# A change to a kernel

A Trainium2 kernel in raw Bass. Each change is traced through the code before it is run; then its result is given, and at the end why.

## The inputs

The reference program's inputs, by name, type and shape:

~~~text
x: float32 [1250, 512]
src: int32 [21250]
dst: int32 [21250]
edge_attr_128: float32 [21250, 128]
edge_attr_64: float32 [21250, 64]
L0_gnn_W_e: float32 [64, 512]
L0_gnn_b_e: float32 [512]
L0_gnn_W1: float32 [512, 1024]
L0_gnn_b1: float32 [1024]
L0_gnn_g1: float32 [1024]
L0_gnn_beta1: float32 [1024]
L0_gnn_W2: float32 [1024, 512]
L0_gnn_b2: float32 [512]
L0_gnn_g2: float32 [512]
L0_gnn_beta2: float32 [512]
L0_gnn_eps: float32 []
L1_gnn_W1: float32 [512, 640]
L1_gnn_b1: float32 [512]
L1_gnn_W2: float32 [512, 512]
L1_gnn_b2: float32 [512]
L1_gnn_W_ih: float32 [1536, 512]
L1_gnn_W_hh: float32 [1536, 512]
L1_gnn_b_ih: float32 [1536]
L1_gnn_b_hh: float32 [1536]
L1_gnn_gamma: float32 [512]
L1_gnn_beta: float32 [512]
L1_gnn_run_mean: float32 [512]
L1_gnn_run_var: float32 [512]
~~~

## The kernel

This version passes the check below. Parts that the changes do not touch are left out, as marked.

~~~python
from contextlib import ExitStack
import concourse.bass as bass
from concourse import mybir
F32 = mybir.dt.float32
F32R = mybir.dt.float32r
I32 = mybir.dt.int32
ALU = mybir.AluOpType
ACT = mybir.ActivationFunctionType
P = 128
N, E, D = 1250, 21250, 512
ED0, ED1 = 64, 128
H0 = 2 * D
EPS = 1e-5
KD = D // P
KH = H0 // P
GROUP = 12
TILES = -(-E // P)
GROUPS = -(-TILES // GROUP)
CHUNK = 4
CHUNKS = -(-TILES // CHUNK)
STEPS = -(-TILES // 2)
BLOCKS = -(-N // P)
RAW, ADD_BANKS, PLACE_BANKS, MSG, HOT, RING = 14, 2, 3, 6, 3, 3
SUM_LAG = 2
TURN_X = 3
BE_HI, BE_LO, WITH_BE = 64, 96, 97
COPY_AFTER, TURN_AFTER, ADD_AFTER = 0, 1, 1
FIN = 4
XB = 2
XQ = BLOCKS // XB
NODE_CHUNKS = [(0, 4 * P), (4 * P, 3 * P), (7 * P, N - 7 * P)]
COLS = {}
# ... lines 33 to 36 left out
NCOLS = sum(w for _, w in COLS.values())
KB = 1024
def rows_in(block):
    return min(P, N - block * P)
def blocks_of(q):
    at, w = NODE_CHUNKS[q]
    return range(at // P, -(-(at + w) // P))
def gnn_program(nc, x, src, dst, attr0, attr1, W_e, b_e, W1, W2, V1h, V1e, v_b1, V2, v_b2, Wg, cols, out):
    with ExitStack() as ctx:
        base = -(-nc.sbuf_base // 64) * 64
        A0 = base + 10 * KB + KB // 2
        B0 = A0 + 64 * KB
        def at(name, shape, dt, offset):
            return nc.alloc_sbuf_tensor_at(name, shape, dt, offset=offset)
        def sem(name):
            return ctx.enter_context(nc.semaphore(name))
        def psum(name, shape):
            return ctx.enter_context(nc.psum_tensor(name, shape, F32))
        small = [base]
        def keep(name, width, dt=F32, parts=P):
            t = at(name, [parts, width], dt, small[0])
            small[0] += -(-width * 4 // 64) * 64
            assert small[0] <= A0, name
            return t
        src_sb = keep("src_sb", TILES, I32)
        dst_i = keep("dst_i", TILES, I32)
        dst_f = keep("dst_f", TILES)
        in_window = keep("in_window", TILES)
        dst_left = keep("dst_left", TILES)
        iota_f = keep("iota_f", P)
        ident = keep("ident", P)
        ones = keep("ones", P)
        ones_r = keep("ones_r", 2, F32R)
        col = keep("col", NCOLS)
        stats = keep("stats", 2 * 18)
        moments = keep("moments", 2 * 4)
        minus_half = keep("minus_half", KD)
        one_eps = keep("one_eps", 1)
        gate_bias = keep("gate_bias", 2 * KD)
        bn_scale = keep("bn_scale", KD)
        bn_bias = keep("bn_bias", KD)
        base_sb = keep("base_sb", GROUPS)
        base_i = keep("base_i", GROUPS, I32)
        left_n = keep("left_n", 4)
        any_left = keep("any_left", 1, I32)
# ... lines 82 to 85 left out
        def vec(name, k=0):
            return col[:, COLS[name][0] + k:COLS[name][0] + k + 1]
# ... lines 88 to 144 left out
                for q, ((_, w), offset) in enumerate(zip(NODE_CHUNKS, (B0 + 32 * KB, A0 + 52 * KB, A0 + 58 * KB)))]
        Wg_raw = at("Wg_raw", [P, 2 * KD * 3 * P], F32, A0 + 20 * KB)
        Wg_hi = [at("Wg_hi0", [P, 2, KD, 3, P], F32R, B0 + 20 * KB), at("Wg_hi1", [P, 2, KD, 3, P], F32R, B0 + 8 * KB)]
        Wg_lo = [at("Wg_lo0", [P, 2, KD, 3, P], F32R, B0 + 116 * KB), at("Wg_lo1", [P, 2, KD, 3, P], F32R, B0 + 80 * KB)]
        Wh_raw = at("Wh_raw", [P, KD * 3 * P], F32, B0 + 122 * KB)
        g_r = at("g_r", [P, 2, 512], F32, B0)
        g_z = at("g_z", [P, 2, 512], F32, B0 + 4 * KB)
        g_n = at("g_n", [P, 512], F32, B0 + 112 * KB)
        g_d = at("g_d", [P, 512], F32, B0 + 114 * KB)
        bn_t = at("bn_t", [P, KD, N], F32, B0 + 92 * KB)
        g_h = at("g_h", [P, 512], F32, A0)
        g_b = at("g_b", [P, 512], F32, A0 + 2 * KB)
        fin = at("fin", [P, FIN, D], F32, A0 + 20 * KB)
        assert B0 + 128 * KB + 4 * N <= nc.sbuf_usable_end
        table_dram = nc.dram_tensor("table_dram", [N, D], F32).ap()
        tables = [x, table_dram]
        banks = psum("banks", [P, 8, 512])
        bank = [banks[:, b, :] for b in range(8)]
        sum_bank = bank[4:6]
# ... lines 164 to 166 left out
        last_bank = [bank[b] for b in (5, 4, 6, 7, 0, 1, 2, 3, 0, 1)]
# ... lines 168 to 178 left out
        var_ready, rstd_ready, bn_ready = map(sem, ("var_ready", "rstd_ready", "bn_ready"))
# ... lines 180 to 183 left out
        wh_in, wh_split = map(sem, ("wh_in", "wh_split"))
        degree_added = sem("degree_added")
        back_turned, back_added, x1_ready, x1_turned, x1_high, x1_low = map(
            sem, ("back_turned", "back_added", "x1_ready", "x1_turned", "x1_high", "x1_low"))
        table_mm, table_ready = map(sem, ("table_mm", "table_ready"))
        table_out = [sem(f"table_out{i}") for i in range(2)]
        m_mm, m_high, m_low = map(sem, ("m_mm", "m_high", "m_low"))
        gate_mm, r_done, z_done, n_in, n_done, gru_done = map(
            sem, ("gate_mm", "r_done", "z_done", "n_in", "n_done", "gru_done"))
        fin_turned, fin_bias, fin_ready = map(sem, ("fin_turned", "fin_bias", "fin_ready"))
        fin_out = [sem(f"fin_out{i}") for i in range(FIN)]
        gate_bias_ready = sem("gate_bias_ready")
        dve_step = sem("dve_step")
        (add_mm, added, relued, low, hot_ready, summed, window_copied, window_turned, window_added,
         attr_high, attr_split) = ([sem(f"{n}{L}") for L in range(2)] for n in (
             "add_mm", "added", "relued", "low", "hot_ready", "summed", "window_copied", "window_turned",
             "window_added", "attr_high", "attr_split"))
        placed, primed = ([sem(f"{n}{L}") for L in range(2)] for n in ("placed", "primed"))
        gathered = [sem(f"gathered{i}") for i in range(RAW)]
# ... lines 203 to 209 left out
        def wait(engine, semaphore, value):
            if not isinstance(value, int) or value > 0:
                engine.wait_ge(semaphore, value)
        def wait_gathered(engine, L, t):
            before = L * len(range(t % RAW, TILES, RAW))
            engine.wait_ge(gathered[t % RAW], (before + t // RAW + 1) * 16)
        def odd(t):
            return t % 2 == 1
        def rows_of(L, t):
            slot = t % RAW
            return raw[L][slot * 2 // RAW][:, slot % (RAW // 2), :]
        def whole(L, t):
            return L == 0 and t % 4 == 3
        def lows(L, tiles):
            return len([t for t in range(tiles) if not whole(L, t)])
        def step_tiles(j):
            return range(2 * j, min(TILES, 2 * j + 2))
        def edge_bank(t):
            i = t // 2
            return place_bank[i % PLACE_BANKS] if odd(t) else add_bank[i % ADD_BANKS]
        def last_step(g):
            return (min(TILES, (g + 1) * GROUP) - 1) // 2
        def chunk_tiles(c):
            return range(c * CHUNK, min(TILES, (c + 1) * CHUNK))
        def chunk_done(c):
            return chunk_tiles(c).stop
        def feature_major(b):
            return b[:, :].rearrange("p (k n) -> p k n", k=KD)
        block = ctx.enter_context(nc.Block())
        @block.sync
        def _(sp):
            def load_chunk(L, c):
                parts = attr_parts[L]
                wait(sp, attr_split[L], c - RING + 1)
                for h in range(P // parts):
                    sp.dma_start(attr[L][h * parts:(h + 1) * parts, c % RING, :],
                                 attr_dram[L][:, c * CHUNK * P:(c + 1) * CHUNK * P]
                                 ).then_inc(attr_in[L][c % RING], 16)
            def load_leftover_attr(L):
                sp.wait_ge(flag_ready, 1)
                left = sp.value_load(left_value, min_val=0, max_val=1)
                with sp.If(left > 0):
                    with sp.Fori(0, TILES) as t:
                        sp.wait_ge(lf_free[L], t + 1)
                        sp.dma_start(attr[L][0:attr_parts[L], 0, 0:P],
                                     attr_dram[L][:, bass.ds(t * P, P)]).then_inc(lf_attr_in[L], 16)
                    sp.wait_ge(agg_done[L], 1)
# ... lines 257 to 296 left out
                    sp.dma_start(V2_raw[:, k, :], V2[k * P:(k + 1) * P, :]).then_inc(v2_in, 16)
            load_leftover_attr(1)
            sp.wait_ge(agg_done[1], 1)
            for m in range(KD):
                if m:
                    sp.wait_ge(wg_split, m)
                part = slice(0, (1 if m == 0 else 2) * KD * 3 * P)
                sp.dma_start(Wg_raw[:, part], Wg[m][:, part]).then_inc(wg_in, 16)
            for b in range(BLOCKS):
                sp.wait_ge(fin_ready, b + 1)
                sp.dma_start(out[b * P:b * P + rows_in(b), :], fin[0:rows_in(b), b % FIN, :]
                             ).then_inc(fin_out[b % FIN], 16)
            for i in range(FIN):
                sp.wait_ge(fin_out[i], 16 * len(range(i, BLOCKS, FIN)))
        @block.gpsimd
        def _(pool):
            def in_register(name, value):
                pool.reg_mov(counts[name], pool.to_reg(value))
                return counts[name]
            counts = {name: pool.alloc_register(f"count_{name}") for name in ("one", "other")}
            def wait_table(L):
                if L == 0:
                    pool.wait_ge(src_in, 16)
                else:
                    for i in range(2):
                        pool.wait_ge(table_out[i], 16 * (BLOCKS // 2))
            def gather(L, t):
                if L == 1:
                    wait_table(1)
                elif t == 2:
                    pool.wait_ge(attr_in[0][0], 32)
                if t >= RAW and odd(t):
                    pool.wait_ge(placed[L], (t - RAW) // 2 + 1)
                elif t >= RAW:
                    pool.wait_ge(low[L], lows(L, t - RAW + 1))
                pool.indirect_dma_start(rows_of(L, t), None, tables[L],
                                        bass.IndirectOffsetOnAxis(ap=src_sb[:, t:t + 1], axis=0)
                                        ).then_inc(gathered[t % RAW], 16)
            def gather_leftover(L):
                pool.wait_ge(flag_ready, 1)
                left = pool.value_load(left_value, min_val=0, max_val=1)
                with pool.If(left > 0):
                    with pool.Fori(0, TILES) as t:
# ... lines 340 to 344 left out
                        pool.indirect_dma_start(rows_of(L, RAW // 2), None, tables[L],
                                                bass.IndirectOffsetOnAxis(ap=lf_idx[:, :], axis=0)
                                                ).then_inc(lf_gathered[L], 16)
            def rstd(n, slot):
                pool.wait_ge(var_ready, n)
                nc.gpsimd.tensor_tensor(moments[:, slot * 4 + 2:slot * 4 + 3], moments[:, slot * 4 + 1:slot * 4 + 2],
                                        minus_half[:, 0:1], ALU.pow).then_inc(rstd_ready, 1)
            nc.gpsimd.iota(iota_i[:, :], [[1, P]], base=0, channel_multiplier=0).then_inc(pool_consts, 1)
            nc.gpsimd.memset(minus_half[:, :], -0.5).then_inc(pool_consts, 1)
            nc.gpsimd.memset(ones[:, :], 1.0).then_inc(pool_consts, 1)
            nc.gpsimd.memset(ident[:, :], 0.0).then_inc(pool_consts, 1)
            nc.gpsimd.memset(v_b2_hl[:, :].bitcast(F32), 0.0).then_inc(pool_consts, 1)
            pool.wait_ge(pool_consts, 5)
# ... lines 358 to 361 left out
            for L in range(2):
# ... lines 363 to 367 left out
                        n += 1
                        rstd(n, c % 2)
                else:
                    n += 1
                    pool.wait_ge(var_ready, n)
                    nc.gpsimd.tensor_tensor(bn_scale[:, :], bn_scale[:, :], minus_half[:, :],
                                            ALU.pow).then_inc(rstd_ready, 1)
                for b in range(BLOCKS):
                    n += 1
                    rstd(n, b % 2)
                if L == 0:
                    pool.wait_ge(back_turned, BLOCKS)
                    for k in range(KD):
                        nc.gpsimd.memset(agg[1][:, k, :], 0.0).then_inc(agg_zero, 1)
                    nc.gpsimd.memset(deg_r[:, :].bitcast(F32), 0.0).then_inc(agg_zero, 1)
        @block.tensor
        def _(pe):
            def product(acc, terms, start=True, stop=True):
                passes = [(a, b) for a_hi, a_lo, b_hi, b_lo in terms for a, b in ((a_hi, b_hi), (a_hi, b_lo), (a_lo, b_hi))]
                for i, (a, b) in enumerate(passes):
                    mm = nc.tensor.matmul(acc, a, b, start=start and i == 0,
                                          stop=stop and i == len(passes) - 1)
                return mm
            def keep_busy(turns):
                for _ in range(turns):
                    nc.tensor.transpose(bank[3][:, 0:P], ident[:, :], ident[:, :])
            def edge_product(L, t):
# ... lines 395 to 406 left out
                for n, (features, W) in enumerate(passes):
                    mm = nc.tensor.matmul(edge_bank(t), features, W, start=n == 0 and not odd(t),
                                          stop=n == len(passes) - 1, skip_group_check=odd(t))
                mm.then_inc(add_mm[L], 1)
            def prime(L):
                anything = (We_hi[0:1, :], x1_hi[0:1, 0, 0:D])[L]
                for b in place_bank:
                    mm = nc.tensor.matmul(b, ones_row[:, :], anything, start=True, stop=True)
                mm.then_inc(primed[L], 1)
                if L == 0:
                    keep_busy(12)
            def sum_product(L, t):
# ... lines 419 to 434 left out
                if L == 1 and t == chunk_tiles(c).stop - 1:
                    mm = degrees(c)
                mm.then_inc(summed[L], 1)
            def degrees(c):
                tiles = chunk_tiles(c)
                g = tiles.start // GROUP
                if tiles.start % GROUP == 0:
                    wait(pe, degree_added, g)
                for t in tiles:
                    stop = t % GROUP == GROUP - 1 or t == TILES - 1
                    mm = nc.tensor.matmul(degree_bank[0:2, 0:P], ones_r[:, :], hot[1][:, c % HOT, t % CHUNK, :],
                                          start=t % GROUP == 0, stop=stop)
                return mm
            def turn_window(L, g):
                pe.wait_ge(window_copied[L], g + 1)
                for k in range(KD):
                    tr = nc.tensor.transpose(sum_bank[g % 2][:, k * P:(k + 1) * P], sums[L][:, g % 2, k * P:(k + 1) * P],
                                             ident[:, :])
                tr.then_inc(window_turned[L], 1)
            def turn_x(b):
                pe.wait_ge(x_in_done[b // XB], 16)
                if b == 0:
                    pe.wait_ge(base_copied, 1)
                else:
                    pe.wait_ge(agg_start, b)
                for k in range(KD):
                    tr = nc.tensor.transpose(start_bank[:, k * P:(k + 1) * P], x_in[:, b, k * P:(k + 1) * P], ident[:, :])
                tr.then_inc(x_turned, 1)
# ... lines 463 to 481 left out
            def leftover(L):
                pe.wait_ge(flag_ready, 1)
                left = pe.value_load(left_value, min_val=0, max_val=1)
                with pe.If(left > 0):
                    K, W = attr_parts[L], (We_raw, V1e_sb)[L]
# ... lines 487 to 506 left out
            def first_product(L, q, acc, terms, start):
                for k, term in enumerate(terms):
                    pe.wait_ge(agg_low[L], q * KD + k + 1)
                    mm = product(acc, [term], start=start and k == 0, stop=k == len(terms) - 1)
                return mm
# ... lines 512 to 523 left out
                def terms(m, q, chunks):
                    ms, (a, w) = slice(m * P, (m + 1) * P), NODE_CHUNKS[q]
                    return [(W_hi[:, k, ms], W_lo[:, k, ms], X_hi[:, k, a:a + w], X_lo[:, k, a:a + w]) for k in chunks]
# ... lines 527 to 584 left out
            leftover(1)
            def gate(m, q, source, g):
                a, w = NODE_CHUNKS[q]
                X_hi = (m_hi, x1_hi)[source][:, :, a:a + w]
                X_lo = m_lo[q][:, :, :] if source == 0 else x1_lo[:, :, a:a + w]
                return [(Wg_hi[m % 2][:, source, k, g, :], Wg_lo[m % 2][:, source, k, g, :],
                         X_hi[:, k, :], X_lo[:, k, :]) for k in range(KD)]
            pe.wait_ge(low[1], TILES)
            pe.wait_ge(wh_split, 1)
            w = NODE_CHUNKS[0][1]
            product(bank[1][:, 0:w], gate(0, 0, 1, 2)).then_inc(gate_mm, 1)
            product(bank[0][:, 0:w], gate(0, 0, 1, 0), stop=False)
            product(bank[3][:, 0:w], gate(0, 0, 1, 1), stop=False)
            n = 0
            for m in range(KD):
                ms = slice(m * P, (m + 1) * P)
                pe.wait_ge(v2_split, m + 1)
                for q, (a, w) in enumerate(NODE_CHUNKS):
# ... lines 603 to 609 left out
                    mm = first_product(1, q, acc, terms, False) if m == 0 else product(acc, terms, start=False)
                    mm.then_inc(m_mm, 1)
                    n += 1
            def turn_back(blocks):
                for b in blocks:
                    r = rows_in(b)
                    if b >= 8:
                        pe.wait_ge(fin_ready, b - 3)
                    for k in range(KD):
                        tr = nc.tensor.transpose(last_bank[b][0:r, k * P:(k + 1) * P], bn_t[:, k, b * P:b * P + r], ident[:, :])
                    tr.then_inc(fin_turned, 1)
            n = 0
            for m in range(KD):
                pe.wait_ge(wg_split, m + 1)
                for a, w in NODE_CHUNKS:
                    if n >= 2:
                        pe.wait_ge(z_done, n - 1)
                        pe.wait_ge(n_in, n - 1)
                    four = bank[4 * (n % 2):4 * (n % 2) + 4]
# ... lines 629 to 631 left out
                    if n == 3 * KD - 1:
                        pe.wait_ge(fin_ready, 1)
                    if n:
                        product(four[1][:, 0:w], gate(m, q, 1, 2)).then_inc(gate_mm, 1)
                    if n == 3 * KD - 1:
                        pe.wait_ge(fin_ready, 2)
                    if n:
                        product(four[0][:, 0:w], gate(m, q, 1, 0), stop=False)
                    if m == 0:
                        pe.wait_ge(m_low, 3 * (KD - 1) + q + 1)
                    product(four[0][:, 0:w], gate(m, q, 0, 0), start=False).then_inc(gate_mm, 1)
                    if n >= 3 * KD - 2:
                        pe.wait_ge(gru_done, n)
                        turn_back(blocks_of(q - 1))
                    if n == 3 * KD - 1:
                        pe.wait_ge(fin_ready, 3)
                    if n == 1:
                        pe.wait_ge(m_low, 3 * KD)
                    product(four[2][:, 0:w], gate(m, q, 0, 2)).then_inc(gate_mm, 1)
                    if n == 3 * KD - 1:
                        pe.wait_ge(fin_ready, 4)
                    if n:
                        product(four[3][:, 0:w], gate(m, q, 1, 1), stop=False)
                    product(four[3][:, 0:w], gate(m, q, 0, 1), start=False).then_inc(gate_mm, 1)
                    n += 1
            pe.wait_ge(gru_done, n)
            turn_back(blocks_of(2))
        @block.scalar
        def _(act):
            def copy(to, of):
                return nc.scalar.activation(to, of, ACT.Copy)
            def copy_window(L, g):
                act.wait_ge(summed[L], min(TILES, (g + 1) * GROUP))
                if g >= 2:
                    act.wait_ge(window_turned[L], g - 1)
                copy(sums[L][:, g % 2, :], sum_bank[g % 2]).then_inc(window_copied[L], 1)
            def high_features(L, c):
                act.wait_ge(attr_in[L][c % RING], (c // RING + 1) * (32, 16)[L])
                if c >= RING:
                    act.wait_ge(add_mm[L], chunk_done(c - RING))
                copy((attr_hl, attr_hi)[L][:, c % RING, :], attr[L][:, c % RING, :]).then_inc(attr_high[L], 1)
                if L == 0:
                    copy(attr_1[0:ED0, c % RING, :], attr[0][0:ED0, c % RING, :]).then_inc(attr_high[0], 1)
            def place(L, t):
                i = t // 2
                wait_gathered(act, L, t)
                if i == 0:
                    act.wait_ge(primed[L], 1)
                elif i >= PLACE_BANKS:
                    last = t - 2 * PLACE_BANKS
                    if whole(L, last):
                        act.wait_ge(relued[L], last + 1)
                    else:
                        act.wait_ge(low[L], lows(L, last + 1))
                copy(edge_bank(t), rows_of(L, t)).then_inc(placed[L], 1)
            def message_high(L, t):
                if odd(t):
                    act.wait_ge(add_mm[L], t + 1)
                else:
                    act.wait_ge(added[L], t // 2 + 1)
                wait(act, summed[L], t - MSG + 1)
                to = msg_whole if whole(L, t) else msg_hi[L]
                nc.scalar.activation(to[:, t % MSG, :], edge_bank(t) if odd(t) else rows_of(L, t),
                                     ACT.Relu).then_inc(relued[L], 1)
            def start_sums(b):
                r = rows_in(b)
                act.wait_ge(x_turned, b + 1)
                if b == 0:
                    act.wait_ge(eps_ready, 1)
                nc.scalar.activation(agg[0][:, :, b * P:b * P + r], feature_major(start_bank)[:, :, 0:r], ACT.Identity,
                                     scale=one_eps[:, 0:1]).then_inc(agg_start, 1)
# ... lines 703 to 722 left out
            def high_of_sums(L, hi):
                act.wait_ge(agg_done[L], 1)
                for a, w in NODE_CHUNKS:
                    for k in range(KD):
                        copy(hi[:, k, a:a + w], agg[L][:, k, a:a + w]).then_inc(agg_high[L], 1)
# ... lines 728 to 734 left out
            def silu(c):
                act.wait_ge(bn_ready, c + 1)
                to = pre[:, c % 2, :] if c < KH else y_t[:, c - KH, :]
                at4 = 4 * (c % 2)
                for a, w in NODE_CHUNKS if c == KH + KD - 1 else [(0, N)]:
                    nc.scalar.activation(to[:, a:a + w], pre[:, c % 2, a:a + w], ACT.Silu, scale=moments[:, at4 + 2:at4 + 3],
                                         bias=moments[:, at4 + 3:at4 + 4]).then_inc(silu_done, 1)
            n = 0
            for c in range(KH + KD):
                if c == KH:
                    silu(c - 1)
                for q, (a, w) in enumerate(NODE_CHUNKS):
# ... lines 747 to 750 left out
                    nc.scalar.activation(pre[:, c % 2, a:a + w], bank[2 + n % 6][:, 0:w], ACT.Identity,
                                         bias=vec("b1", c) if c < KH else vec("b2", c - KH)).then_inc(mlp_out, 1)
                    n += 1
                    if q == 0 and c not in (0, KH):
# ... lines 755 to 762 left out
            n = 0
            for m in range(KD):
                for a, w in NODE_CHUNKS:
                    act.wait_ge(m_mm, n + 1)
                    copy(m_hi[:, m, a:a + w], bank[4 + n % 3][:, 0:w]).then_inc(m_high, 1)
                    n += 1
            act.wait_ge(gate_bias_ready, 1)
            def last_norm(blocks):
                for b in blocks:
                    r, at4 = rows_in(b), 4 * (b % 2)
                    act.wait_ge(fin_bias, b + 1)
                    if b >= FIN:
                        act.wait_ge(fin_out[b % FIN], 16 * (b // FIN))
                    nc.scalar.activation(fin[0:r, b % FIN, :], last_bank[b][0:r, :], ACT.Identity,
                                         scale=moments[0:r, at4 + 2:at4 + 3],
                                         bias=moments[0:r, at4 + 3:at4 + 4]).then_inc(fin_ready, 1)
            n = 0
            for m in range(KD):
                for a, w in NODE_CHUNKS:
                    four = bank[4 * (n % 2):4 * (n % 2) + 4]
                    act.wait_ge(gate_mm, 4 * n + 2)
                    if n >= 2:
                        act.wait_ge(gru_done, n - 1)
                    nc.scalar.activation(g_r[:, n % 2, 0:w], four[0][:, 0:w], ACT.Sigmoid,
                                         bias=gate_bias[:, m:m + 1]).then_inc(r_done, 1)
                    if n >= 3 * KD - 2:
                        last_norm(blocks_of(n % 3 - 1))
                    act.wait_ge(n_in, n + 1)
                    if n:
                        act.wait_ge(gru_done, n)
                    nc.scalar.activation(g_n[:, 0:w], g_r[:, n % 2, 0:w], ACT.Tanh,
                                         bias=vec("b_ih", 2 * KD + m)).then_inc(n_done, 1)
                    act.wait_ge(gate_mm, 4 * n + 4)
                    nc.scalar.activation(g_z[:, n % 2, 0:w], four[3][:, 0:w], ACT.Sigmoid,
                                         bias=gate_bias[:, KD + m:KD + m + 1]).then_inc(z_done, 1)
                    n += 1
            last_norm(blocks_of(2))
        @block.vector
        def _(dve):
            steps = [0]
            def link(ins):
                steps[0] += 1
                ins.then_inc(dve_step, 1)
                dve.wait_ge(dve_step, steps[0])
            def low_part(to, value, high):
                return nc.vector.tensor_tensor(to, value, high.bitcast(F32), ALU.subtract)
            def split(hi, lo, raw):
                link(nc.vector.tensor_copy(hi, raw))
                return low_part(lo, raw, hi)
            def count_left():
                link(nc.vector.tensor_scalar(dst_left[:, :], in_window[:, :], 0.0, None, ALU.is_lt))
                link(nc.vector.scalar_tensor_tensor(dst_left[:, :], in_window[:, :], float(P - 1), dst_left[:, :],
                                                    ALU.is_gt, ALU.add))
                link(nc.vector.scalar_tensor_tensor(dst_left[:, :], dst_f[:, :], 0.0, dst_left[:, :], ALU.is_ge, ALU.mult))
                link(nc.vector.tensor_reduce(left_n[:, 0:1], dst_left[:, :], mybir.AxisListType.X, ALU.add))
                link(nc.vector.scalar_tensor_tensor(dst_left[:, :], dst_f[:, :], 1.0, dst_left[:, :], ALU.add, ALU.mult))
                link(nc.vector.tensor_scalar(dst_left[:, :], dst_left[:, :], -1.0, None, ALU.add))
                nc.vector.nop().then_inc(left_ready, 1)
            def left_flag():
                dve.wait_ge(left_counted, 1)
                nc.vector.tensor_scalar(any_left[0:1, :], misc[0:1, 16:17], 0.0, None, ALU.is_gt).then_inc(flag_ready, 1)
            dve.wait_ge(dst_in, 16)
            nc.vector.tensor_copy(dst_f[:, :], dst_i[:, :]).then_inc(dst_ready, 1)
# ... lines 826 to 839 left out
            nc.vector.scalar_tensor_tensor(We_hi[be, :], be_hi[be, :].bitcast(F32), ident[be, BE_HI:BE_HI + 1], be_lo[be, :],
                                           ALU.mult, ALU.add).then_inc(we_split, 1)
            dve.wait_ge(cols_in, 16)
            nc.vector.tensor_scalar(one_eps[:, :], vec("eps"), 1.0, None, ALU.add).then_inc(eps_ready, 1)
            dve.wait_ge(base_ready, 1)
            nc.vector.tensor_scalar(base_sb[:, :], misc[:, 0:GROUPS], float(N - P), None, ALU.min).then_inc(base_copied, 1)
            dve.wait_ge(base_copied, 1)
            for g in range(GROUPS):
# ... lines 848 to 851 left out
            def low_features(L, c):
                dve.wait_ge(attr_high[L], (c + 1) * (2, 1)[L])
                s = c % RING
                if L == 0:
                    i = low_part(attr_hl[ED0:P, s, :], attr[0][ED0:P, s, :], attr_hl[ED0:P, s, :])
                else:
                    i = low_part(attr_lo[:, s, :], attr[1][:, s, :], attr_hi[:, s, :])
                i.then_inc(attr_split[L], 1)
            def one_hots(L, c):
                if c >= HOT:
                    dve.wait_ge(summed[L], chunk_done(c - HOT))
                tiles = chunk_tiles(c)
                nodes = iota_f[:, :].unsqueeze(1).broadcast_to([P, len(tiles), P])
                own = in_window[:, tiles.start:tiles.stop].unsqueeze(2).broadcast_to([P, len(tiles), P])
                nc.vector.tensor_tensor(hot[L][:, c % HOT, 0:len(tiles), :], nodes, own, ALU.is_equal).then_inc(hot_ready[L], 1)
            def low_message(L, t):
                dve.wait_ge(relued[L], t + 1)
                nc.vector.scalar_tensor_tensor(msg_lo[L][:, t % MSG, :], edge_bank(t) if odd(t) else rows_of(L, t), 0.0,
                                               msg_hi[L][:, t % MSG, :].bitcast(F32), ALU.max,
                                               ALU.subtract).then_inc(low[L], 1)
            def add_product(L, t):
                wait_gathered(dve, L, t)
                dve.wait_ge(add_mm[L], t + 1)
                nc.vector.tensor_tensor(rows_of(L, t), edge_bank(t), rows_of(L, t),
                                        ALU.add).then_inc(added[L], 1)
            def add_window(L, g):
                first_node = dve.value_load(base_i[0:1, g:g + 1], min_val=0, max_val=N - P)
# ... lines 879 to 885 left out
                here = agg[L][:, :, bass.ds(first_node, P)]
                nc.vector.tensor_tensor(here, feature_major(sum_bank[g % 2]), here, ALU.add).then_inc(window_added[L], 1)
                if L == 1:
                    if g:
# ... lines 890 to 892 left out
            def add_step(L, g):
                step = last_step(g) + SUM_LAG + ADD_AFTER
                return max(step, TURN_X + BLOCKS) if L == 0 and g == 0 else step
            W1_FIRST = 2
            def split_w1(m):
                ms = slice(m * P, (m + 1) * P)
                split(W1_hi[:, :, ms], W1_lo[:, :, ms], W1_raw[:, :, ms]).then_inc(w1_split, 1)
            def split_w2(k):
                split(W2_hi[:, k, :], W2_lo[:, k, :], W2_raw[:, k, :]).then_inc(w2_split, 1)
            def split_v2(m):
                ms = slice(m * P, (m + 1) * P)
                split(V2_hi[:, :, ms], V2_lo[:, :, ms], V2_raw[:, :, ms]).then_inc(v2_split, 1)
            def split_wh():
                dve.wait_ge(wh_in, 16)
                wh = [t[:, 1, :, :, :].rearrange("p k g n -> p (k g n)") for t in (Wg_hi[0], Wg_lo[0])]
                split(*wh, Wh_raw[:, :]).then_inc(wh_split, 1)
# ... lines 909 to 974 left out
            def low_of_sums(L, hi, lo):
                for q, (a, w) in enumerate(NODE_CHUNKS):
                    for k in range(KD):
                        dve.wait_ge(agg_high[L], q * KD + k + 1)
                        low_part(lo[:, k, a:a + w], agg[L][:, k, a:a + w], hi[:, k, a:a + w]).then_inc(agg_low[L], 1)
            def add_stats(slot, parts, q, value):
                at = slot * 18 + q * 6
                return nc.vector.bn_stats(stats[0:parts, at:at + 6], value)
            def variance(slot, parts, n):
                link(nc.vector.bn_aggr(moments[0:parts, slot * 4:slot * 4 + 2], stats[0:parts, slot * 18:slot * 18 + 6 * n]))
                at4 = slot * 4 + 1
                nc.vector.tensor_scalar(moments[0:parts, at4:at4 + 1], moments[0:parts, at4:at4 + 1], EPS, None,
                                        ALU.add).then_inc(var_ready, 1)
# ... lines 988 to 990 left out
            def rstd_now():
                rstds[0] += 1
                dve.wait_ge(rstd_ready, rstds[0])
            def node_stats(c, q):
                a, w = NODE_CHUNKS[q]
                dve.wait_ge(mlp_out, 3 * c + q + 1)
                return add_stats(c % 2, P, q, pre[:, c % 2, a:a + w])
            def split_hidden(c):
                dve.wait_ge(silu_done, c + 1)
                split(s_hi[:, c, :], s_lo[:, c, :], pre[:, c % 2, :]).then_inc(s_split, 1)
            for c in range(KH + KD):
# ... lines 1002 to 1014 left out
                nc.vector.tensor_tensor(moments[:, at4 + 3:at4 + 4], beta, moments[:, at4 + 3:at4 + 4],
                                        ALU.subtract).then_inc(bn_ready, 1)
                if c < KH:
                    if c == 0:
# ... lines 1019 to 1028 left out
                if c == KH + 1:
# ... lines 1030 to 1035 left out
                    nc.vector.scalar_tensor_tensor(v_b2_hl[0:2, :], v_b2_hl[0:2, :].bitcast(F32), ident[0:2, 0:1], v_b2_raw[:, :],
                                                   ALU.mult, ALU.add).then_inc(vb2_split, 1)
            def normalize(to, parts, slot):
                rstd_now()
                return nc.vector.tensor_scalar(to, lnx[0:parts, slot, :], moments[0:parts, slot * 4:slot * 4 + 1],
                                               moments[0:parts, slot * 4 + 2:slot * 4 + 3], ALU.subtract, ALU.mult)
            dve.wait_ge(rows_in_done, 32)
            for t in range(BLOCKS + 3):
# ... lines 1044 to 1066 left out
                if b >= 0:
# ... lines 1068 to 1071 left out
                    nc.vector.tensor_tensor(table_sb[0:r, b % 2, :], bank[4 + b % 2][0:r, :], vb1_bc[0:r, :],
                                            ALU.add).then_inc(table_ready, 1)
            edges(1)
            dve.wait_ge(v2_in, 16 * KD)
# ... lines 1076 to 1078 left out
            def split_gates(m):
                dve.wait_ge(wg_in, 16 * (m + 1))
                parts = 1 if m == 0 else 2
                flat = (t[:, 0:parts, :, :, :].rearrange("p a k g n -> p (a k g n)") for t in (Wg_hi[m % 2], Wg_lo[m % 2]))
                split(*flat, Wg_raw[:, 0:parts * KD * 3 * P]).then_inc(wg_split, 1)
# ... lines 1084 to 1092 left out
            nc.vector.tensor_tensor(gate_bias[:, :], col[:, at_ih:at_ih + 2 * KD], col[:, at_hh:at_hh + 2 * KD],
                                    ALU.add).then_inc(gate_bias_ready, 1)
            at_var = COLS["run_var"][0]
            nc.vector.tensor_scalar(bn_scale[:, :], col[:, at_var:at_var + KD], EPS, None, ALU.add).then_inc(var_ready, 1)
            rstd_now()
            a = {name: COLS[name][0] for name in ("gamma", "beta", "run_mean")}
            link(nc.vector.tensor_tensor(bn_scale[:, :], bn_scale[:, :], col[:, a["gamma"]:a["gamma"] + KD], ALU.mult))
            link(nc.vector.tensor_tensor(bn_bias[:, :], bn_scale[:, :], col[:, a["run_mean"]:a["run_mean"] + KD], ALU.mult))
            link(nc.vector.tensor_tensor(bn_bias[:, :], col[:, a["beta"]:a["beta"] + KD], bn_bias[:, :], ALU.subtract))
            def last_blocks(blocks):
                def last_bias(b):
                    r, at4 = rows_in(b), 4 * (b % 2)
                    rstd_now()
                    nc.vector.scalar_tensor_tensor(moments[0:r, at4 + 3:at4 + 4], moments[0:r, at4:at4 + 1], -1.0,
                                                   moments[0:r, at4 + 2:at4 + 3], ALU.mult, ALU.mult).then_inc(fin_bias, 1)
                for b in blocks:
                    r = rows_in(b)
                    dve.wait_ge(fin_turned, b + 1)
                    link(add_stats(b % 2, r, 0, last_bank[b][0:r, :]))
                    if b >= 2:
                        dve.wait_ge(fin_ready, b - 1)
                    variance(b % 2, r, 1)
                    if b > blocks.start:
                        last_bias(b - 1)
                last_bias(blocks.stop - 1)
            n = 0
            for m in range(KD):
                for q, (a, w) in enumerate(NODE_CHUNKS):
                    if n >= 3 * KD - 2:
                        last_blocks(blocks_of(q - 1))
                    four = bank[4 * (n % 2):4 * (n % 2) + 4]
                    gr, gz, gn, gd = g_r[:, n % 2, 0:w], g_z[:, n % 2, 0:w], g_n[:, 0:w], g_d[:, 0:w]
                    gh, gb = g_h[:, 0:w], g_b[:, 0:w]
                    link(nc.vector.tensor_tensor(gh, x1_hi[:, m, a:a + w].bitcast(F32), x1_lo[:, m, a:a + w].bitcast(F32),
                                                 ALU.add))
                    link(nc.vector.tensor_scalar(gb, gh, 2.0, bn_bias[:, m:m + 1], ALU.mult, ALU.add))
                    dve.wait_ge(r_done, n + 1)
                    dve.wait_ge(gate_mm, 4 * n + 3)
                    link(nc.vector.scalar_tensor_tensor(gr, four[1][:, 0:w], vec("b_hh", 2 * KD + m), gr, ALU.add, ALU.mult))
                    nc.vector.tensor_tensor(gr, gr, four[2][:, 0:w], ALU.add).then_inc(n_in, 1)
                    dve.wait_ge(n_done, n + 1)
                    link(nc.vector.tensor_tensor(gd, gh, gn, ALU.subtract))
                    dve.wait_ge(z_done, n + 1)
                    link(nc.vector.tensor_tensor(gd, gd, gz, ALU.mult))
                    link(nc.vector.tensor_tensor(gd, gd, gn, ALU.add))
                    nc.vector.scalar_tensor_tensor(bn_t[:, m, a:a + w], gd, bn_scale[:, m:m + 1], gb,
                                                   ALU.mult, ALU.add).then_inc(gru_done, 1)
                    n += 1
                    if q == 0 and m + 1 < KD:
                        split_gates(m + 1)
            last_blocks(blocks_of(2))
def kernel(**inputs):
    import numpy as np
    import concourse.bacc as bacc
    from concourse.bass_utils import run_bass_kernel_spmd
    a = {k: np.asarray(v) for k, v in inputs.items()}
    def by_tile(index, fill, tiles=TILES):
        full = np.full(tiles * P, fill, index.dtype)
        full[:E] = index
        return full.reshape(tiles, P).T
    def turned(attr):
        full = np.zeros((attr.shape[1], (TILES + CHUNK) * P), attr.dtype)
        full[:, :E] = attr.T
        return full
# ... lines 1157 to 1183 left out
    args = [nc.dram_tensor(k, v.shape, mybir.dt.from_np(v.dtype), kind="ExternalInput").ap() for k, v in arrays.items()]
    args.append(nc.dram_tensor("out", (N, D), F32, kind="ExternalOutput").ap())
# ... lines 1186 to 1189 left out
~~~

## The check

Each version is built for the chip and then run in the instruction-level simulator with its race detector on. The run must end, and the outputs must be finite and agree with the reference within bounds. A version can fail by a data race, a semaphore race, a deadlock, NaN or inf, wrong values, a read of memory that it has not written, or a refusal by the build. The simulator fills memory that was never written with NaN and refuses most reads of bytes that still belong to an earlier tile.

## Change 1, to the kernel above

~~~diff
--- before.py
+++ after.py
@@ -69,7 +69,7 @@
         ones_r = keep("ones_r", 2, F32R)
         col = keep("col", NCOLS)
         stats = keep("stats", 2 * 18)
-        moments = keep("moments", 2 * 4)
+        moments = keep("moments", 3 * 4)
         minus_half = keep("minus_half", KD)
         one_eps = keep("one_eps", 1)
         gate_bias = keep("gate_bias", 2 * KD)
@@ -151,6 +151,7 @@
         g_z = at("g_z", [P, 2, 512], F32, B0 + 4 * KB)
         g_n = at("g_n", [P, 512], F32, B0 + 112 * KB)
         g_d = at("g_d", [P, 512], F32, B0 + 114 * KB)
+        g_s = at("g_s", [P, 512], F32, A0 + 4 * KB)
         bn_t = at("bn_t", [P, KD, N], F32, B0 + 92 * KB)
         g_h = at("g_h", [P, 512], F32, A0)
         g_b = at("g_b", [P, 512], F32, A0 + 2 * KB)
@@ -235,6 +236,9 @@
             return chunk_tiles(c).stop
         def feature_major(b):
             return b[:, :].rearrange("p (k n) -> p k n", k=KD)
+        last_width = NODE_CHUNKS[2][1]
+        last_pieces = [(0, P), (P, last_width - P)]
+        last_piece_blocks = [blocks_of(2)[:1], blocks_of(2)[1:]]
         block = ctx.enter_context(nc.Block())
         @block.sync
         def _(sp):
@@ -374,7 +378,7 @@
                                             ALU.pow).then_inc(rstd_ready, 1)
                 for b in range(BLOCKS):
                     n += 1
-                    rstd(n, b % 2)
+                    rstd(n, b % (2 + L))
                 if L == 0:
                     pool.wait_ge(back_turned, BLOCKS)
                     for k in range(KD):
@@ -639,8 +643,11 @@
                         product(four[0][:, 0:w], gate(m, q, 1, 0), stop=False)
                     if m == 0:
                         pe.wait_ge(m_low, 3 * (KD - 1) + q + 1)
+                    if n == 3 * KD - 1:
+                        pe.wait_ge(gru_done, n)
+                        turn_back(blocks_of(q - 1))
                     product(four[0][:, 0:w], gate(m, q, 0, 0), start=False).then_inc(gate_mm, 1)
-                    if n >= 3 * KD - 2:
+                    if n == 3 * KD - 2:
                         pe.wait_ge(gru_done, n)
                         turn_back(blocks_of(q - 1))
                     if n == 3 * KD - 1:
@@ -650,12 +657,27 @@
                     product(four[2][:, 0:w], gate(m, q, 0, 2)).then_inc(gate_mm, 1)
                     if n == 3 * KD - 1:
                         pe.wait_ge(fin_ready, 4)
-                    if n:
-                        product(four[3][:, 0:w], gate(m, q, 1, 1), stop=False)
-                    product(four[3][:, 0:w], gate(m, q, 0, 1), start=False).then_inc(gate_mm, 1)
+                        for i, (at_node, width) in enumerate(last_pieces):
+                            if i:
+                                pe.wait_ge(r_done, n + 1)
+                            here, span = four[(3, 0)[i]][:, at_node:at_node + width], slice(at_node, at_node + width)
+                            for source in (1, 0):
+                                terms = [(W_hi, W_lo, X_hi[:, span], X_lo[:, span])
+                                         for W_hi, W_lo, X_hi, X_lo in gate(m, q, source, 1)]
+                                mm = product(here, terms, start=source == 1, stop=source == 0)
+                            mm.then_inc(gate_mm, 1)
+                    else:
+                        if n:
+                            product(four[3][:, 0:w], gate(m, q, 1, 1), stop=False)
+                        product(four[3][:, 0:w], gate(m, q, 0, 1), start=False).then_inc(gate_mm, 1)
                     n += 1
-            pe.wait_ge(gru_done, n)
-            turn_back(blocks_of(2))
+            for i, blocks in enumerate(last_piece_blocks):
+                pe.wait_ge(gru_done, n + i)
+                turn_back(blocks)
+                if i == 0:
+                    pe.wait_ge(fin_ready, blocks_of(1).stop)
+                    for _ in range(12):
+                        nc.tensor.transpose(last_bank[6][:, 0:P], ident[:, :], ident[:, :])
         @block.scalar
         def _(act):
             def copy(to, of):
@@ -769,7 +791,7 @@
             act.wait_ge(gate_bias_ready, 1)
             def last_norm(blocks):
                 for b in blocks:
-                    r, at4 = rows_in(b), 4 * (b % 2)
+                    r, at4 = rows_in(b), 4 * (b % 3)
                     act.wait_ge(fin_bias, b + 1)
                     if b >= FIN:
                         act.wait_ge(fin_out[b % FIN], 16 * (b // FIN))
@@ -792,11 +814,14 @@
                         act.wait_ge(gru_done, n)
                     nc.scalar.activation(g_n[:, 0:w], g_r[:, n % 2, 0:w], ACT.Tanh,
                                          bias=vec("b_ih", 2 * KD + m)).then_inc(n_done, 1)
-                    act.wait_ge(gate_mm, 4 * n + 4)
-                    nc.scalar.activation(g_z[:, n % 2, 0:w], four[3][:, 0:w], ACT.Sigmoid,
-                                         bias=gate_bias[:, KD + m:KD + m + 1]).then_inc(z_done, 1)
+                    pieces = last_pieces if n == 3 * KD - 1 else [(0, w)]
+                    for i, (at_node, width) in enumerate(pieces):
+                        span = slice(at_node, at_node + width)
+                        act.wait_ge(gate_mm, 4 * n + 4 + i)
+                        nc.scalar.activation(g_z[:, n % 2, span], four[(3, 0)[i]][:, span], ACT.Sigmoid,
+                                             bias=gate_bias[:, KD + m:KD + m + 1]).then_inc(z_done, 1)
                     n += 1
-            last_norm(blocks_of(2))
+            last_norm(blocks_of(2)[:-1])
         @block.vector
         def _(dve):
             steps = [0]
@@ -1101,20 +1126,30 @@
             link(nc.vector.tensor_tensor(bn_bias[:, :], col[:, a["beta"]:a["beta"] + KD], bn_bias[:, :], ALU.subtract))
             def last_blocks(blocks):
                 def last_bias(b):
-                    r, at4 = rows_in(b), 4 * (b % 2)
+                    r, at4 = rows_in(b), 4 * (b % 3)
                     rstd_now()
                     nc.vector.scalar_tensor_tensor(moments[0:r, at4 + 3:at4 + 4], moments[0:r, at4:at4 + 1], -1.0,
                                                    moments[0:r, at4 + 2:at4 + 3], ALU.mult, ALU.mult).then_inc(fin_bias, 1)
                 for b in blocks:
-                    r = rows_in(b)
+                    r, at4 = rows_in(b), 4 * (b % 3)
                     dve.wait_ge(fin_turned, b + 1)
                     link(add_stats(b % 2, r, 0, last_bank[b][0:r, :]))
-                    if b >= 2:
-                        dve.wait_ge(fin_ready, b - 1)
-                    variance(b % 2, r, 1)
+                    if b >= 3:
+                        dve.wait_ge(fin_ready, b - 2)
+                    link(nc.vector.bn_aggr(moments[0:r, at4:at4 + 2], stats[0:r, b % 2 * 18:b % 2 * 18 + 6]))
+                    nc.vector.tensor_scalar(moments[0:r, at4 + 1:at4 + 2], moments[0:r, at4 + 1:at4 + 2], EPS, None,
+                                            ALU.add).then_inc(var_ready, 1)
                     if b > blocks.start:
                         last_bias(b - 1)
-                last_bias(blocks.stop - 1)
+                b = blocks.stop - 1
+                if b < BLOCKS - 1:
+                    last_bias(b)
+                else:
+                    r, at4 = rows_in(b), 4 * (b % 3)
+                    rstd_now()
+                    dve.wait_ge(fin_out[b % FIN], 16 * (b // FIN))
+                    nc.vector.tensor_scalar(fin[0:r, b % FIN, :], last_bank[b][0:r, :], moments[0:r, at4:at4 + 1],
+                                            moments[0:r, at4 + 2:at4 + 3], ALU.subtract, ALU.mult).then_inc(fin_ready, 1)
             n = 0
             for m in range(KD):
                 for q, (a, w) in enumerate(NODE_CHUNKS):
@@ -1131,12 +1166,24 @@
                     link(nc.vector.scalar_tensor_tensor(gr, four[1][:, 0:w], vec("b_hh", 2 * KD + m), gr, ALU.add, ALU.mult))
                     nc.vector.tensor_tensor(gr, gr, four[2][:, 0:w], ALU.add).then_inc(n_in, 1)
                     dve.wait_ge(n_done, n + 1)
-                    link(nc.vector.tensor_tensor(gd, gh, gn, ALU.subtract))
-                    dve.wait_ge(z_done, n + 1)
-                    link(nc.vector.tensor_tensor(gd, gd, gz, ALU.mult))
-                    link(nc.vector.tensor_tensor(gd, gd, gn, ALU.add))
-                    nc.vector.scalar_tensor_tensor(bn_t[:, m, a:a + w], gd, bn_scale[:, m:m + 1], gb,
-                                                   ALU.mult, ALU.add).then_inc(gru_done, 1)
+                    if n < 3 * KD - 1:
+                        link(nc.vector.tensor_tensor(gd, gh, gn, ALU.subtract))
+                        dve.wait_ge(z_done, n + 1)
+                        link(nc.vector.tensor_tensor(gd, gd, gz, ALU.mult))
+                        link(nc.vector.tensor_tensor(gd, gd, gn, ALU.add))
+                        nc.vector.scalar_tensor_tensor(bn_t[:, m, a:a + w], gd, bn_scale[:, m:m + 1], gb,
+                                                       ALU.mult, ALU.add).then_inc(gru_done, 1)
+                    else:
+                        gs = g_s[:, 0:w]
+                        link(nc.vector.tensor_tensor(gd, gh, gn, ALU.subtract))
+                        nc.vector.tensor_scalar(gd, gd, bn_scale[:, m:m + 1], None, ALU.mult)
+                        link(nc.vector.scalar_tensor_tensor(gs, gn, bn_scale[:, m:m + 1], gb, ALU.mult, ALU.add))
+                        for i, (at_node, width) in enumerate(last_pieces):
+                            span = slice(at_node, at_node + width)
+                            dve.wait_ge(z_done, n + 1 + i)
+                            link(nc.vector.tensor_tensor(gd[:, span], gd[:, span], gz[:, span], ALU.mult))
+                            nc.vector.tensor_tensor(bn_t[:, m, a + at_node:a + at_node + width], gd[:, span], gs[:, span],
+                                                    ALU.add).then_inc(gru_done, 1)
                     n += 1
                     if q == 0 and m + 1 < KD:
                         split_gates(m + 1)
~~~

### Trace

1. The hunks in order.
 - `moments` goes from 8 to 12 floats per partition; 48 bytes still round up to 64, so later `keep` offsets do not move.
 - `g_s` is a new 2 KiB tensor at A0 + 4 KB.
 - `last_width` = 354, `last_pieces` = (0,128), (128,226), `last_piece_blocks` = [7] and [8, 9].
 - gpsimd: the `rstd` slot becomes `b % 3` for L = 1.
 - PE: `turn_back` at n = 11 moves ahead of the closing product of `four[0]`. The z gate of n = 11 splits over `four[3]` and `four[0]`. The tail turns block 7, then makes 12 filler transposes, then turns 8 and 9.
 - ACT: `last_norm` uses slot `b % 3`, z is done in pieces, and the tail drops block 9.
 - DVE: `last_blocks` uses three moment slots and normalizes block 9 itself with `.then_inc(fin_ready, 1)`. The n = 11 update is in two pieces through `g_s`.

2. Space. `g_h` covers A0 to A0+2K, `g_b` A0+2K to A0+4K, `g_s` A0+4K to A0+6K, and `fin` starts at A0+20K. None of these overlap. Lines 88 to 144, which place other tensors, are left out, so an older owner of A0+4K cannot be named. `g_s` is written at n = 11 before its only reads.

3. PE at n = 11: m = 3, q = 2, `four` = banks 4 to 7. `fin_ready` 1 frees bank 5 and `fin_ready` 2 frees bank 4. The source-1 product opens a group in bank 4. Then comes `pe.wait_ge(gru_done, n)` with 11, and blocks 4, 5, 6 turn into banks 0, 1, 2. Does the transposing disturb the open group? The Trainium skill's PSUM page confines a first matmul's clearing to its own bank, so bank 4 keeps its bits. Banks 0 to 2 held the gates of n = 10, whose reads end before `gru_done` 11.

4. Could the moved wait deadlock? `gru_done` 11 needs DVE to finish n = 10, which needs `gate_mm` up to 44, all issued at n = 10. ACT's `last_norm(blocks_of(0))` at n = 10 needs `fin_bias` 1 to 4. Those come from `last_blocks(blocks_of(0))`, whose transposes PE issues at n = 10 after `gru_done` 10. No cycle forms.

5. Counts of `gate_mm`. Entering n = 11, 44 have been made; `four[1]` makes 45, `four[0]` 46, `four[2]` 47, and the pieces 48 and 49. ACT waits 46 for r, DVE waits 47, and z waits `4 * n + 4 + i` = 48 and 49. The second piece reuses bank 4 behind `pe.wait_ge(r_done, n + 1)` = 12, so ACT's sigmoid read of bank 4 is complete. The first piece goes to bank 7 after `fin_ready` 4. Each piece starts its own group with source 1 and closes it with source 0. Widths 128 and 226 fit a bank.

6. `z_done` reaches 12 and 13, and DVE waits `n + 1 + i` = 12, 13. `gru_done` becomes 12 and 13, which PE waits for as `n + i` with n = 12. Piece 0 is nodes 896 to 1023, exactly block 7; piece 1 is 1024 to 1249, blocks 8 and 9. `g_z[:, 1]` was last read at n = 9, and ACT has waited `gru_done` 11.

7. DVE's in-place `tensor_scalar(gd, gd, ...)` is not linked. Is its result read too soon? The `g_s` instruction follows it and is linked, and DVE then waits on `dve_step` before the piece multiply. The Vector engine page of the Trainium skill says a semaphore, or one intervening DVE op, removes the stale read. Here both lie between. Algebra: (h−n)·s·z + (n·s + gb) equals the old ((h−n)·z + n)·s + gb.

8. Tail PE. Block 7 goes to bank 3, last read as z of n = 10. The filler waits `fin_ready` 7, so ACT has read block 6 out of bank 2, and DVE's statistics preceded that. Blocks 8 and 9 go to banks 0 and 1 behind `fin_ready` 5 and 6, already covered.

9. Moment slots. Block b writes slot `b % 3` after `fin_ready` b − 2, meaning block b − 3 has been normalized: b = 9 waits 7, block 6. gpsimd's slots match, and the L = 0 layer norm stays on two slots. `stats` keeps two slots, used on DVE only, with links.

10. `fin_ready` now has two producers: ACT for blocks 0 to 8, DVE for block 9. sync reads it as an ordered count: `sp.wait_ge(fin_ready, b + 1)` and then it sends `fin[..., b % FIN, :]`. The question is whether DVE's increment is held behind ACT's eighth and ninth.

11. Follow DVE through blocks 7, 8, 9.
 - b = 8: waits `fin_ready` 6, then `last_bias(7)` raises `fin_bias` to 8.
 - b = 9: waits `fin_turned` 10 and `fin_ready` 7, then raises `var_ready`; `last_bias(8)` raises `fin_bias` to 9.
 - Then `rstd_now()` waits for gpsimd, which needs only `var_ready`, raised already.
 - Then `dve.wait_ge(fin_out[b % FIN], 16 * (b // FIN))` is `fin_out[1] >= 32`: blocks 1 and 5 have been stored, which implies `fin_ready` 6 only.
 - Then the `tensor_scalar` writes `fin` slot 1 and increments `fin_ready`.
No wait in this chain names `fin_ready` 8 or 9.

12. Follow ACT. Block 7 needs `fin_bias` 8 and `fin_out[3] >= 16`. Block 8 needs `fin_bias` 9 and `fin_out[0] >= 32`, the store of block 4. So ACT's block 8 becomes runnable at the same DVE point that lets DVE go on to block 9, and the two run concurrently. The count can stand at 8 from ACT (blocks 0 to 7) plus 1 from DVE, making 9. Sync's wait for block 8, `fin_ready >= 9`, is then met although `fin` slot 0 has not been rewritten. It would store the old block 4 rows or a half-written slot.

13. Does another wait save it? Sync's earlier waits are of the same count, and `fin_out` waits protect slot reuse, not the identity of the increment. The engines are independent and order only through semaphores, as the architecture page of the Trainium skill states. On a typical schedule ACT's block 8 may well finish first, leaving values right. Still, the wait for 9 can be met by either increment, on the printed code, with nothing ordering them.

14. Weighing. Banks, slots, counts and the piece split all close. The one fault is the second producer of `fin_ready`: DVE's increment for block 9 is unordered with ACT's for block 8, and sync's wait at 9 can be met by either. The data race on `fin` slot 0 is a consequence of it. The forecast is that the race detector reports a semaphore race on `fin_ready`.

Verdict before the run: it fails with a semaphore race (chance of passing: 8 in 100).

### Result

The version failed with a semaphore race.

~~~text
SemaphoreRace: DVE (I-12722) increments semaphore 173:fin_ready from 9 to 10 and is not ordered after SP (I-496)'s wait for it >= 8, which can be met by Activation (I-9570) (incremented it to 8) and also by this update: on hardware the wait may pass after either.
~~~

## Trying a fix

Steps 10 to 14 found it: DVE's block 9 increment, 9 to 10, races SP's wait for `fin_ready` >= 8, block 7's, which Activation's increment to 8 should meet. DVE is ordered only after 7. Block 9 needs a DVE-only count; `fin_bias` stops at 9, so keeps both engines concurrent.

~~~diff
--- before.py
+++ after.py
@@ -308,5 +308,8 @@
                 sp.dma_start(Wg_raw[:, part], Wg[m][:, part]).then_inc(wg_in, 16)
             for b in range(BLOCKS):
-                sp.wait_ge(fin_ready, b + 1)
+                if b < BLOCKS - 1:
+                    sp.wait_ge(fin_ready, b + 1)
+                else:
+                    sp.wait_ge(fin_bias, BLOCKS)
                 sp.dma_start(out[b * P:b * P + rows_in(b), :], fin[0:rows_in(b), b % FIN, :]
                              ).then_inc(fin_out[b % FIN], 16)
@@ -1150,5 +1153,5 @@
                     dve.wait_ge(fin_out[b % FIN], 16 * (b // FIN))
                     nc.vector.tensor_scalar(fin[0:r, b % FIN, :], last_bank[b][0:r, :], moments[0:r, at4:at4 + 1],
-                                            moments[0:r, at4 + 2:at4 + 3], ALU.subtract, ALU.mult).then_inc(fin_ready, 1)
+                                            moments[0:r, at4 + 2:at4 + 3], ALU.subtract, ALU.mult).then_inc(fin_bias, 1)
             n = 0
             for m in range(KD):
~~~

`fin_ready` now ends at 9 with ACT as sole producer, and `fin_bias` reaches 10 from DVE alone. ACT waits for at most 9 there, and DVE's tenth increment follows the nine counted ones. SP's last wait covers the write of `fin` slot 1. No printed wait needs `fin_ready` 10. The remaining risk is a second fault in the z pieces or the unlinked `gd` scaling, hidden by the first message. Chance of passing: 88 in 100.

The patched version passed the check.

The pass confirms that `fin_bias`, incremented by DVE alone, can carry block 9's hand-off and that no second fault showed; the patched version was not run on a chip. The patch cures the fault and adds no wait between ACT's block 8 and DVE's block 9, so it gives up nothing of the change. "Block 9 needs a DVE-only count" is too strong: a DVE wait for `fin_ready` 9 before its `tensor_scalar` would order the increment too.

## Why change 1 failed

The deciding rule comes from the message and the code: an increment that a `wait_ge` did not count, but that could meet it too early, must be ordered after that wait, or after the increments it counted.

The original kernel had the same SP wait, but ACT alone incremented `fin_ready`, and the Trainium skill's PSUM page calls ScalarE's queue strict FIFO.

DVE's increment can bring the count from 7 to 8, and SP would then send block 7 from `fin` slot 3 before ACT has written it. That can happen on a chip, since its engines synchronize only through semaphores, but no chip run was made to show wrong output.

The trace in hindsight. The forecast before the run was right. Steps 10 and 11 decided it: "No wait in this chain names `fin_ready` 8 or 9." Steps 12 and 13 work out the exposure only at SP's wait for 9, slot 0 and block 8. At SP's wait for 8 the exposure is slot 3 and block 7; step 11's own finding already covers that wait, since 7 + 1 = 8. Step 13's "may well finish first" fits the run, where DVE's increment came last. Step 2 rests partly on left-out lines for earlier owners of the `g_s` bytes; the patched version, which keeps `g_s` there, settles that doubt for the check. It likewise keeps the unlinked `gd` write of step 7 and the three moment slots of step 9.

To carry over. When a change gives part of a counted hand-off to another engine, check that each increment is ordered, for each wait it could meet too early, after that wait or after the increments that the wait counts, or count each engine's items on a semaphore that this engine alone increments.
